# Pacing of the embedding gathers on the GpSimd queue: which gathers wait for one-hot progress and which for steps of the top layers

A Trainium2 kernel in raw Bass, reviewed for correctness before it was run.

## The reference

~~~python
import numpy as np
import jax
import jax.numpy as jnp
def _softmax(x, axis=-1):
    return jax.nn.softmax(x, axis=axis)
def _gelu(x):
    return jax.nn.gelu(x, approximate=True)
def _silu(x):
    return jax.nn.silu(x)
def _sigmoid(x):
    return jax.nn.sigmoid(x)
def _layernorm(x, axis=-1, eps=1e-05):
    m = jnp.mean(x, axis=axis, keepdims=True)
    v = jnp.var(x, axis=axis, keepdims=True)
    return (x - m) / jnp.sqrt(v + eps)
def _scatter_add(tgt, idx, src, axis=0):
    return tgt.at[idx].add(src)
def _segment_sum(src, seg, n):
    return jax.ops.segment_sum(src, seg, n)
kernel_name = 'mk_dlrm_tower_d1_rec_r8_5a60a1'
def setup_inputs(seed: int=0):
    np.random.seed(seed)
    _w = jnp.asarray
    def _rec_inputs():
        import jax
        import jax.numpy as jnp
        _tk = jax.random.key(seed)
        ids = jnp.stack([jax.random.randint(jax.random.fold_in(_tk, 200 + f), (512,), 0, v, jnp.int32) for f, v in enumerate([1250, 12500, 1000, 1000, 1250, 1250, 1000, 1000, 1000, 12500, 125000, 12500, 1250, 12500, 12500, 12500, 1250, 12500, 12500, 1000, 1250, 1000, 1250, 1000, 1250, 1000])], axis=1)
        tbl_0 = 0.05 * jax.random.normal(jax.random.fold_in(_tk, 500 + 0), (1250, 128), jnp.float32)
        tbl_1 = 0.05 * jax.random.normal(jax.random.fold_in(_tk, 500 + 1), (12500, 128), jnp.float32)
        tbl_2 = 0.05 * jax.random.normal(jax.random.fold_in(_tk, 500 + 2), (1000, 128), jnp.float32)
        tbl_3 = 0.05 * jax.random.normal(jax.random.fold_in(_tk, 500 + 3), (1000, 128), jnp.float32)
        tbl_4 = 0.05 * jax.random.normal(jax.random.fold_in(_tk, 500 + 4), (1250, 128), jnp.float32)
        tbl_5 = 0.05 * jax.random.normal(jax.random.fold_in(_tk, 500 + 5), (1250, 128), jnp.float32)
        tbl_6 = 0.05 * jax.random.normal(jax.random.fold_in(_tk, 500 + 6), (1000, 128), jnp.float32)
        tbl_7 = 0.05 * jax.random.normal(jax.random.fold_in(_tk, 500 + 7), (1000, 128), jnp.float32)
        tbl_8 = 0.05 * jax.random.normal(jax.random.fold_in(_tk, 500 + 8), (1000, 128), jnp.float32)
        tbl_9 = 0.05 * jax.random.normal(jax.random.fold_in(_tk, 500 + 9), (12500, 128), jnp.float32)
        tbl_10 = 0.05 * jax.random.normal(jax.random.fold_in(_tk, 500 + 10), (125000, 128), jnp.float32)
        tbl_11 = 0.05 * jax.random.normal(jax.random.fold_in(_tk, 500 + 11), (12500, 128), jnp.float32)
        tbl_12 = 0.05 * jax.random.normal(jax.random.fold_in(_tk, 500 + 12), (1250, 128), jnp.float32)
        tbl_13 = 0.05 * jax.random.normal(jax.random.fold_in(_tk, 500 + 13), (12500, 128), jnp.float32)
        tbl_14 = 0.05 * jax.random.normal(jax.random.fold_in(_tk, 500 + 14), (12500, 128), jnp.float32)
        tbl_15 = 0.05 * jax.random.normal(jax.random.fold_in(_tk, 500 + 15), (12500, 128), jnp.float32)
        tbl_16 = 0.05 * jax.random.normal(jax.random.fold_in(_tk, 500 + 16), (1250, 128), jnp.float32)
        tbl_17 = 0.05 * jax.random.normal(jax.random.fold_in(_tk, 500 + 17), (12500, 128), jnp.float32)
        tbl_18 = 0.05 * jax.random.normal(jax.random.fold_in(_tk, 500 + 18), (12500, 128), jnp.float32)
        tbl_19 = 0.05 * jax.random.normal(jax.random.fold_in(_tk, 500 + 19), (1000, 128), jnp.float32)
        tbl_20 = 0.05 * jax.random.normal(jax.random.fold_in(_tk, 500 + 20), (1250, 128), jnp.float32)
        tbl_21 = 0.05 * jax.random.normal(jax.random.fold_in(_tk, 500 + 21), (1000, 128), jnp.float32)
        tbl_22 = 0.05 * jax.random.normal(jax.random.fold_in(_tk, 500 + 22), (1250, 128), jnp.float32)
        tbl_23 = 0.05 * jax.random.normal(jax.random.fold_in(_tk, 500 + 23), (1000, 128), jnp.float32)
        tbl_24 = 0.05 * jax.random.normal(jax.random.fold_in(_tk, 500 + 24), (1250, 128), jnp.float32)
        tbl_25 = 0.05 * jax.random.normal(jax.random.fold_in(_tk, 500 + 25), (1000, 128), jnp.float32)
        _rk = jax.random.fold_in(_tk, 7)
        r_dense_proj = -0.000520686 + 1.00062 * jax.random.normal(jax.random.fold_in(_rk, 101), (512, 128), jnp.float32)
        W_top1 = 0.0405887 * jax.random.normal(jax.random.fold_in(_tk, 801), (607, 512), jnp.float32)
        W_top2 = 0.0441942 * jax.random.normal(jax.random.fold_in(_tk, 802), (512, 256), jnp.float32)
        W_top3 = 0.0625 * jax.random.normal(jax.random.fold_in(_tk, 803), (256, 1), jnp.float32)
        b_top1 = jnp.zeros((512,), jnp.float32)
        b_top2 = jnp.zeros((256,), jnp.float32)
        return (r_dense_proj, ids, tbl_0, tbl_1, tbl_2, tbl_3, tbl_4, tbl_5, tbl_6, tbl_7, tbl_8, tbl_9, tbl_10, tbl_11, tbl_12, tbl_13, tbl_14, tbl_15, tbl_16, tbl_17, tbl_18, tbl_19, tbl_20, tbl_21, tbl_22, tbl_23, tbl_24, tbl_25, W_top1, b_top1, W_top2, b_top2, W_top3)
    r_dense_proj, ids, tbl_0, tbl_1, tbl_2, tbl_3, tbl_4, tbl_5, tbl_6, tbl_7, tbl_8, tbl_9, tbl_10, tbl_11, tbl_12, tbl_13, tbl_14, tbl_15, tbl_16, tbl_17, tbl_18, tbl_19, tbl_20, tbl_21, tbl_22, tbl_23, tbl_24, tbl_25, W_top1, b_top1, W_top2, b_top2, W_top3 = _rec_inputs()
    def _L0_rec_setup():
        import jax, jax.numpy as jnp
        import numpy as np
        key = jax.random.key(seed)
        k1, k2 = jax.random.split(key)
        B, N_SPARSE, D = (2048, 26, 128)
        dense_proj = jax.random.normal(k1, (B, D), dtype=jnp.float32)
        sparse_embs = jax.random.normal(k2, (B, N_SPARSE, D), dtype=jnp.float32)
        return {'dense_proj': dense_proj, 'sparse_embs': sparse_embs}
    _L0_rec_all = _L0_rec_setup()
    _L0_rec_in = {k: v for k, v in _L0_rec_all.items() if k in ()}
    del _L0_rec_all
    return {'r_dense_proj': r_dense_proj, 'ids': ids, 'tbl_0': tbl_0, 'tbl_1': tbl_1, 'tbl_2': tbl_2, 'tbl_3': tbl_3, 'tbl_4': tbl_4, 'tbl_5': tbl_5, 'tbl_6': tbl_6, 'tbl_7': tbl_7, 'tbl_8': tbl_8, 'tbl_9': tbl_9, 'tbl_10': tbl_10, 'tbl_11': tbl_11, 'tbl_12': tbl_12, 'tbl_13': tbl_13, 'tbl_14': tbl_14, 'tbl_15': tbl_15, 'tbl_16': tbl_16, 'tbl_17': tbl_17, 'tbl_18': tbl_18, 'tbl_19': tbl_19, 'tbl_20': tbl_20, 'tbl_21': tbl_21, 'tbl_22': tbl_22, 'tbl_23': tbl_23, 'tbl_24': tbl_24, 'tbl_25': tbl_25, 'W_top1': W_top1, 'b_top1': b_top1, 'W_top2': W_top2, 'b_top2': b_top2, 'W_top3': W_top3}
def reference(r_dense_proj, ids, tbl_0, tbl_1, tbl_2, tbl_3, tbl_4, tbl_5, tbl_6, tbl_7, tbl_8, tbl_9, tbl_10, tbl_11, tbl_12, tbl_13, tbl_14, tbl_15, tbl_16, tbl_17, tbl_18, tbl_19, tbl_20, tbl_21, tbl_22, tbl_23, tbl_24, tbl_25, W_top1, b_top1, W_top2, b_top2, W_top3):
    import jax
    import jax.numpy as jnp
    def _L0_rec_ref(dense_proj, sparse_embs):
        import jax, jax.numpy as jnp
        import numpy as np
        all_vecs = jnp.concatenate([dense_proj[:, None, :], sparse_embs], axis=1)
        n = all_vecs.shape[1]
        interactions = jnp.einsum('bnd,bmd->bnm', all_vecs, all_vecs)
        rows, cols = np.triu_indices(n, k=1)
        interact_flat = interactions[:, rows, cols]
        return jnp.concatenate([dense_proj, interact_flat], axis=1)
    e = jnp.stack([tbl_0[ids[:, 0]], tbl_1[ids[:, 1]], tbl_2[ids[:, 2]], tbl_3[ids[:, 3]], tbl_4[ids[:, 4]], tbl_5[ids[:, 5]], tbl_6[ids[:, 6]], tbl_7[ids[:, 7]], tbl_8[ids[:, 8]], tbl_9[ids[:, 9]], tbl_10[ids[:, 10]], tbl_11[ids[:, 11]], tbl_12[ids[:, 12]], tbl_13[ids[:, 13]], tbl_14[ids[:, 14]], tbl_15[ids[:, 15]], tbl_16[ids[:, 16]], tbl_17[ids[:, 17]], tbl_18[ids[:, 18]], tbl_19[ids[:, 19]], tbl_20[ids[:, 20]], tbl_21[ids[:, 21]], tbl_22[ids[:, 22]], tbl_23[ids[:, 23]], tbl_24[ids[:, 24]], tbl_25[ids[:, 25]]], axis=1)
    z = _L0_rec_ref(r_dense_proj, e)
    z = z.reshape(z.shape[0], -1)
    h = jnp.concatenate([z, r_dense_proj], axis=1)
    h = jnp.maximum(h @ W_top1 + b_top1, 0.0)
    h = jnp.maximum(h @ W_top2 + b_top2, 0.0)
    y = h @ W_top3
    return y
_drawn_inputs = setup_inputs
def setup_inputs(seed=0):
    import zlib
    import numpy as np
    out = dict(_drawn_inputs(seed))
    spreads = {'b_top1': (0.0, 0.1), 'b_top2': (0.0, 0.1)}
    factors = {}
    for name, (base, spread) in spreads.items():
        noise = np.random.default_rng([zlib.crc32(name.encode()), seed]).standard_normal(out[name].shape)
        drawn = base * np.exp(spread * noise) if base else spread * noise
        out[name] = jnp.asarray(drawn.astype(out[name].dtype))
    for name, factor in factors.items():
        out[name] = (out[name] * factor).astype(out[name].dtype)
    return out
~~~

## The kernel before

This version passed the check below.

~~~python
from contextlib import ExitStack
import concourse.bass as bass
from concourse import mybir
F32 = mybir.dt.float32
F32R = mybir.dt.float32r
I32 = mybir.dt.int32
I16 = mybir.dt.int16
ALU = mybir.AluOpType
ACT = mybir.ActivationFunctionType
P = 128
TILES = 4
D = 128
FEATURES = 26
VECS = FEATURES + 1
NPAIRS = VECS * (VECS - 1) // 2
S = 4
QUAD = P // S
GROUPS = P // S
UNIT = 8
UNITS = GROUPS // UNIT
GBANKS = 2
HID1, HID2 = 512, 256
HP = 125
ROUNDS = [[2], [3], [6], [7, 8], [19, 21], [23, 25], [0, 4], [5]]
NK = [8, 8, 8, 8, 8, 8, 10, 10]
NR = len(ROUNDS)
WIDE = 2
ONEHOT = [f for fs in ROUNDS for f in fs]
FIRST_OF = [sum(len(fs) for fs in ROUNDS[:r]) for r in range(NR)]
NH = len(ONEHOT)
MAXK = max(NK)
GATHERED = [f for f in range(FEATURES) if f not in ONEHOT]
BATCHES = [GATHERED[0:4], GATHERED[4:8], GATHERED[8:11], GATHERED[11:14]]
NB = len(BATCHES)
MAXB = max(len(b) for b in BATCHES)
PIECE = 2
FIRST_PIECES = 2
PIECES = [(r, i) for r in range(NR) for i in range(NK[r] // PIECE)]
TSLOTS = 3
PSLOTS = 3
HOTS = PIECE * PSLOTS
GSLOTS = 8
NG = len(GATHERED)
AFTER_HOT = {n: 2 * n - 3 if n < 12 else 21 + (15 * (n - 12)) // 11 for n in range(4, 45)}
W1_AFTER_HOT = [42, 46, 50]
DENSE_W1_AFTER_HOT = 54
W2_AFTER_HOT = 60
IN_LAYER1 = {45: 0, 50: 1}
IN_LAYER2 = {48: 0, 54: 1}
FBANKS = 4
WARM_UPS = 16
SLOT_OF = [0] + [f + 1 for f in GATHERED] + [f + 1 for f in ONEHOT]
FIRST_GATHERED = 1
FIRST_HOT = 1 + len(GATHERED)
HALF = VECS // 2
PAIR_COLS = HALF + 1
THIRDS = 3
THIRD = VECS // THIRDS
KROWS = THIRD * PAIR_COLS
def order_of_work():
    def gram(t, *units):
        return [("gram", t, u) for u in units]
    def batch(t, i):
        return [("batch", t, i)]
    def hot(r):
        return [("hot", r)]
    out = hot(0) + hot(1) + hot(2) + batch(0, 0) + hot(3) + [("dense",)] + batch(0, 1) + hot(4)
    out += batch(0, 2) + batch(0, 3) + hot(5) + batch(1, 0) + hot(6) + batch(1, 1) + batch(1, 2)
    out += hot(7) + batch(1, 3) + batch(2, 0) + gram(0, 0, 1) + batch(2, 1) + gram(0, 2, 3) + batch(2, 2)
    out += gram(1, 0) + [("turn", 0)] + gram(1, 1) + [("l1", 0)] + gram(1, 2) + [("h1t", 0)] + batch(2, 3)
    out += gram(1, 3) + [("l2", 0)] + gram(2, 0) + [("turn", 1)] + batch(3, 0) + gram(2, 1) + [("l1", 1)]
    out += gram(2, 2) + [("h1t", 1)] + batch(3, 1) + gram(2, 3) + [("l2", 1)] + batch(3, 2)
    out += [("turn", 2), ("l1", 2)] + batch(3, 3) + gram(3, 0) + [("h1t", 2)] + gram(3, 1, 2, 3)
    out += [("l2", 2), ("turn", 3), ("l1", 3), ("h1t", 3), ("l2", 3)]
    return out
STEPS = order_of_work()
FILLS = []
for step in STEPS:
    if step[0] == "hot":
        FILLS += [("fill", FIRST_OF[step[1]] + k) for k in range(len(ROUNDS[step[1]]))]
    elif step[0] in ("dense", "batch"):
        FILLS.append(step)
FILL_OF = {s: i for i, s in enumerate(FILLS)}
assert sorted(FILLS) == sorted([("dense",)] + [("fill", o) for o in range(NH)]
                               + [("batch", t, i) for t in range(TILES) for i in range(NB)])
LAST_FILL = [max(i for i, s in enumerate(FILLS) if s[0] != "batch" or s[1] == t) for t in range(TILES)]
BY_DVE = [i >= FILL_OF["batch", 2, 0] for i in range(len(FILLS))]
L2_BANK = FBANKS - 1
LAST_HOT = FILL_OF["fill", NH - 1]
FREED = [b for b in [(LAST_HOT + 1 + k) % FBANKS for k in range(FBANKS)] if b != L2_BANK]
BANK_OF = [i % FBANKS if i <= LAST_HOT else FREED[(i - LAST_HOT - 1) % len(FREED)] for i in range(len(FILLS))]
FORMER = [max([j for j in range(i) if BANK_OF[j] == BANK_OF[i]], default=None) for i in range(len(FILLS))]
LAST_IN_L2 = max(i for i in range(len(FILLS)) if BANK_OF[i] == L2_BANK)
LANDS = [16 * sum(len(BATCHES[m % NB]) for m in range(n % GSLOTS, n + 1, GSLOTS)) for n in range(TILES * NB)]
def piece(r, i):
    return PIECES.index((r, i))
BC_LANDS = [16 * (r // TSLOTS + 1) for r in range(NR)]
TABLE_LANDS = [32 * sum(len(ROUNDS[m]) for m in range(r % TSLOTS, r + 1, TSLOTS)) for r in range(NR)]
def build(nc, ins, out):
    tables = [ins[f"tbl_{f}"] for f in range(FEATURES)]
    W1, W2 = ins["W_top1"], ins["W_top2"]
    assert all(tables[f].shape[0] == HP * NK[r] for r in range(NR) for f in ROUNDS[r])
    with ExitStack() as ctx:
        def sb(name, shape, dt):
            return ctx.enter_context(nc.sbuf_tensor(name, shape, dt))
        def sem(name):
            return ctx.enter_context(nc.semaphore(name))
        vec = sb("vec", [P, TILES, P, QUAD], F32)
        gathered = sb("gathered", [P, GSLOTS, MAXB, D], F32)
        dense = sb("dense", [P, TILES, D], F32)
        dense_t = sb("dense_t", [P, TILES, P], F32)
        ids_sb = sb("ids_sb", [P, TILES, FEATURES], I32)
        ident = sb("ident", [P, P], F32)
        row_id8_i = sb("row_id8_i", [P, 8], I32)
        row_id8 = sb("row_id8", [P, 8], F32)
        row_id10_i = sb("row_id10_i", [P, 10], I32)
        row_id10 = sb("row_id10", [P, 10], F32)
        tab_raw = sb("tab_raw", [P, TSLOTS, WIDE, MAXK * D], F32)
        ids_bc = sb("ids_bc", [P, TSLOTS, WIDE, TILES * P], I16)
        tab_hi = sb("tab_hi", [P, PSLOTS, WIDE, PIECE * D], F32R)
        tab_lo = sb("tab_lo", [P, PSLOTS, WIDE, PIECE * D], F32R)
        hot = sb("hot", [P, HOTS, WIDE, TILES * P], F32R)
        w1_raw = sb("w1_raw", [P, THIRDS, HID1], F32)
        w1_hi = sb("w1_hi", [P, THIRDS, HID1], F32R)
        w1_lo = sb("w1_lo", [P, THIRDS, HID1], F32R)
        w1_dense = sb("w1_dense", [P, HID1], F32)
        w1_second = sb("w1_second", [P, HID1], F32)
        w2_raw = sb("w2_raw", [P, 4, HID2], F32)
        b2_raw = sb("b2_raw", [2, HID2], F32)
        b2_hi = sb("b2_hi", [2, HID2], F32R)
        b2_halves = sb("b2_halves", [2, HID2], F32R)
        ones = sb("ones", [2, P], F32R)
        w3_bc = sb("w3_bc", [P, HID2], F32)
        second = sb("second", [P, PAIR_COLS], I32)
        pairs = sb("pairs", [P, 2, PAIR_COLS, GROUPS], F32)
        by_sample = sb("by_sample", [P, 2, QUAD, PAIR_COLS], F32)
        turned_hi = sb("turned_hi", [P, 2, THIRDS, P], F32R)
        turned_lo = sb("turned_lo", [P, 2, THIRDS, P], F32R)
        h1 = sb("h1", [P, HID1], F32)
        h1t_hi = sb("h1t_hi", [P, 4, P], F32R)
        y = sb("y", [P, TILES], F32)
        fill_ps = ctx.enter_context(nc.psum_tensor("fill_ps", [P, FBANKS, 512], F32))
        gram_ps = ctx.enter_context(nc.psum_tensor("gram_ps", [P, GBANKS, 512], F32))
        l1_ps = ctx.enter_context(nc.psum_tensor("l1_ps", [P, HID1], F32))
        turn_ps = ctx.enter_context(nc.psum_tensor("turn_ps", [P, 4, P], F32))
        w2_hi = hot[:, 0, :, :].rearrange("p w (k n) -> p (w k) n", n=HID2)
        w2_lo = hot[:, 1, :, :].rearrange("p w (k n) -> p (w k) n", n=HID2)
        h1t_lo = hot[:, 2, 0, :].rearrange("p (k q) -> p k q", q=P)
        l2_out = fill_ps[:, L2_BANK, 0:HID2]
        ids_landed = sem("ids_landed")
        dense_landed = sem("dense_landed")
        w1_landed = [sem(f"w1_landed{k}") for k in range(THIRDS)]
        dense_w1_landed = sem("dense_w1_landed")
        w2_landed = sem("w2_landed")
        w3_landed = sem("w3_landed")
        b2_landed = sem("b2_landed")
        second_landed = sem("second_landed")
        first_pieces_landed = [sem(f"first_pieces_landed{i}") for i in range(FIRST_PIECES)]
        table_landed = [sem(f"table_landed{i}") for i in range(TSLOTS)]
        bc_landed = [sem(f"bc_landed{i}") for i in range(TSLOTS)]
        batch_landed = [sem(f"batch_landed{i}") for i in range(GSLOTS)]
        ident_zeroed = sem("ident_zeroed")
        ident_made = sem("ident_made")
        row_ids_made = sem("row_ids_made")
        row_ids_cast = sem("row_ids_cast")
        pads_zeroed = sem("pads_zeroed")
        pairs_zeroed = sem("pairs_zeroed")
        bias_rows_set = sem("bias_rows_set")
        ones_set = sem("ones_set")
        tab_hi_made = sem("tab_hi_made")
        tab_lo_made = sem("tab_lo_made")
        hot_made = sem("hot_made")
        piece_used = sem("piece_used")
        fill_made = sem("fill_made")
        dense_turned = sem("dense_turned")
        fill_copied_act = sem("fill_copied_act")
        fill_copied_dve = sem("fill_copied_dve")
        gram_made = sem("gram_made")
        first_taken = sem("first_taken")
        second_taken = sem("second_taken")
        by_sample_made = sem("by_sample_made")
        turned = sem("turned")
        turned_hi_made = sem("turned_hi_made")
        turned_lo_made = sem("turned_lo_made")
        w1_summed = sem("w1_summed")
        w1_hi_made = sem("w1_hi_made")
        w1_lo_made = sem("w1_lo_made")
        l1_made = sem("l1_made")
        h1_made = sem("h1_made")
        h1t_made = sem("h1t_made")
        h1t_hi_made = sem("h1t_hi_made")
        h1t_lo_made = sem("h1t_lo_made")
        w2_hi_made = sem("w2_hi_made")
        w2_lo_made = sem("w2_lo_made")
        b2_hi_made = sem("b2_hi_made")
        b2_lo_made = sem("b2_lo_made")
        b2_halves_made = sem("b2_halves_made")
        l2_made = sem("l2_made")
        y_made = sem("y_made")
        out_written = sem("out_written")
        def fill_copy(copy, step, bank):
            src = fill_ps[:, bank, :]
            if step[0] == "fill":
                return copy(vec[:, :, :, FIRST_HOT + step[1]].rearrange("p t (g s) -> p t g s", s=S),
                            src.rearrange("p (s g t) -> p t g s", t=TILES, s=S))
            if step[0] == "dense":
                return copy(vec[:, :, :, 0].rearrange("p t (g s) -> p t g s", s=S),
                            src.rearrange("p (t s g) -> p t g s", t=TILES, s=S))
            n = len(BATCHES[step[2]])
            first = FIRST_GATHERED + sum(len(b) for b in BATCHES[:step[2]])
            return copy(vec[:, step[1], :, first:first + n].rearrange("p (g s) n -> p g s n", s=S),
                        src[:, 0:n * P].rearrange("p (n s g) -> p g s n", n=n, s=S))
        def wait_copied(eng, i):
            n = sum(BY_DVE[:i + 1])
            eng.wait_ge(fill_copied_act, i + 1 - n)
            if n:
                eng.wait_ge(fill_copied_dve, n)
        def wait_piece_used(eng, c):
            r, i = PIECES[c]
            if i == NK[r] // PIECE - 1:
                eng.wait_ge(fill_made, FILL_OF["fill", FIRST_OF[r] + len(ROUNDS[r]) - 1] + 1)
            else:
                eng.wait_ge(piece_used, c + 1 - r)
        def gram_block(i, columns):
            return gram_ps[:, i % GBANKS, 0:UNIT * VECS].rearrange("p (g a) -> p a g", g=UNIT)[:, columns, :]
        def pair_block(t, u, columns):
            return pairs[:, t % 2, columns, UNIT * u:UNIT * (u + 1)]
        block = ctx.enter_context(nc.Block())
        @block.sync
        def _(sp):
            def load_tables(r):
                slot = r % TSLOTS
                if r >= TSLOTS:
                    sp.wait_ge(hot_made, PIECE * (piece(r - TSLOTS, 0) + NK[r - TSLOTS] // PIECE))
                n = len(ROUNDS[r])
                own_ids = ins["ids_hot"][FIRST_OF[r]:FIRST_OF[r] + n, :].rearrange("(o n) q -> o (n q)", o=1)
                sp.dma_start(ids_bc[:, slot, 0:n, :].rearrange("p n q -> p (n q)"),
                             own_ids.to_broadcast([P, n * TILES * P])).then_inc(bc_landed[slot], 16)
                if r >= TSLOTS:
                    sp.wait_ge(tab_lo_made, piece(r - TSLOTS, 0) + NK[r - TSLOTS] // PIECE)
                for k, f in enumerate(ROUNDS[r]):
                    src = tables[f].rearrange("(p k) d -> p (k d)", p=HP)
                    first = FIRST_PIECES * PIECE * D if r == 0 else 0
                    for a, b in ((0, 112), (112, HP)):
                        sp.dma_start(tab_raw[a:b, slot, k, first:NK[r] * D], src[a:b, first:]) \
                            .then_inc(table_landed[slot], 16)
            sp.dma_start(ids_sb[:], ins["ids"].rearrange("(q t) f -> q t f", t=TILES)).then_inc(ids_landed, 16)
            for r in range(NR):
                load_tables(r)
                if r == TSLOTS:
                    sp.dma_start(dense[:], ins["r_dense_proj"].rearrange("(q t) d -> q t d", t=TILES)) \
                        .then_inc(dense_landed, 16)
            for k in range(THIRDS):
                sp.wait_ge(hot_made, W1_AFTER_HOT[k])
                sp.dma_start(w1_raw[:, k, :], ins["w1_pairs"][k]).then_inc(w1_landed[k], 16)
            sp.wait_ge(hot_made, DENSE_W1_AFTER_HOT)
            sp.dma_start(w1_dense[:], W1[0:D, :]).then_inc(dense_w1_landed, 16)
            sp.dma_start(w1_second[:], W1[D + NPAIRS:D + NPAIRS + D, :]).then_inc(dense_w1_landed, 16)
            sp.wait_ge(hot_made, W2_AFTER_HOT)
            sp.dma_start(second[:], ins["second"]).then_inc(second_landed, 16)
            sp.dma_start(w2_raw[:], W2.rearrange("(k p) n -> p k n", p=P)).then_inc(w2_landed, 16)
            sp.dma_start(b2_raw[:], ins["b_top2"].rearrange("(a n) -> a n", a=1).to_broadcast([2, HID2])) \
                .then_inc(b2_landed, 16)
            sp.dma_start(w3_bc[:], ins["W_top3"].rearrange("n o -> o n").to_broadcast([P, HID2])) \
                .then_inc(w3_landed, 16)
            sp.wait_ge(y_made, TILES)
            sp.dma_start(out.rearrange("(q t) o -> q (t o)", t=TILES), y[:]).then_inc(out_written, 16)
            sp.wait_ge(out_written, 16)
        @block.gpsimd
        def _(pool):
            nc.gpsimd.iota(row_id8_i[:], pattern=[[1, 8]], base=0, channel_multiplier=8).then_inc(row_ids_made, 1)
            nc.gpsimd.iota(row_id10_i[:], pattern=[[1, 10]], base=0, channel_multiplier=10) \
                .then_inc(row_ids_made, 1)
            nc.gpsimd.memset(ident[:], 0.0).then_inc(ident_zeroed, 1)
            pool.wait_ge(ident_zeroed, 1)
            nc.gpsimd.affine_select(out=ident[:], in_=ident[:], compare_op=ALU.not_equal, fill=1.0, base=0,
                                    pattern=[[-1, P]], channel_multiplier=1).then_inc(ident_made, 1)
            pool.wait_ge(ident_made, 1)
            nc.gpsimd.memset(turned_hi[96:P, :, :, :].bitcast(F32), 1.0).then_inc(bias_rows_set, 1)
            pool.wait_ge(bias_rows_set, 1)
            nc.gpsimd.memset(turned_lo[96:P, :, :, :].bitcast(F32), 0.0).then_inc(bias_rows_set, 1)
            nc.gpsimd.memset(ones[:].bitcast(F32), 1.0).then_inc(ones_set, 1)
            pool.wait_ge(bias_rows_set, 2)
            pool.wait_ge(ids_landed, 16)
            for t in range(TILES):
                for i in range(NB):
                    n = t * NB + i
                    if n >= GSLOTS:
                        pool.wait_ge(fill_made, FILL_OF["batch", (n - GSLOTS) // NB, (n - GSLOTS) % NB] + 1)
                    for j, f in enumerate(BATCHES[i]):
                        number = NG * t + GATHERED.index(f)
                        if number in AFTER_HOT:
                            pool.wait_ge(hot_made, AFTER_HOT[number])
                        if number in IN_LAYER1:
                            pool.wait_ge(turned, IN_LAYER1[number] + 1)
                        if number in IN_LAYER2:
                            pool.wait_ge(h1t_made, IN_LAYER2[number] + 1)
                        pool.indirect_dma_start(
                            out=gathered[:, n % GSLOTS, j, :], out_offset=None, in_=tables[f],
                            in_offset=bass.IndirectOffsetOnAxis(ap=ids_sb[:, t, f:f + 1], axis=0),
                        ).then_inc(batch_landed[n % GSLOTS], 16)
        @block.scalar
        def _(act):
            src = tables[ONEHOT[0]].rearrange("(p k) d -> p (k d)", p=HP)
            for i in range(FIRST_PIECES):
                rows = slice(PIECE * D * i, PIECE * D * (i + 1))
                for a, b in ((0, 112), (112, HP)):
                    act.dma_start(tab_raw[a:b, 0, 0, rows], src[a:b, rows]).then_inc(first_pieces_landed[i], 16)
            def split_piece(c):
                r, i = PIECES[c]
                if r == 0 and i < FIRST_PIECES:
                    act.wait_ge(first_pieces_landed[i], 32)
                elif i == (FIRST_PIECES if r == 0 else 0):
                    act.wait_ge(table_landed[r % TSLOTS], TABLE_LANDS[r])
                if c >= PSLOTS:
                    wait_piece_used(act, c - PSLOTS)
                n = len(ROUNDS[r])
                nc.scalar.copy(tab_hi[0:HP, c % PSLOTS, 0:n, :],
                               tab_raw[0:HP, r % TSLOTS, 0:n, PIECE * D * i:PIECE * D * (i + 1)]) \
                    .then_inc(tab_hi_made, 1)
            def split_w1(k):
                act.wait_ge(w1_landed[k], 16)
                nc.scalar.copy(w1_hi[:, k, :], w1_raw[:, k, :]).then_inc(w1_hi_made, 1)
            def copy_fill(i):
                act.wait_ge(fill_made, i + 1)
                if FILLS[i] == ("dense",):
                    nc.scalar.copy(dense_t[:], fill_ps[:, BANK_OF[i], :].rearrange("p (t q) -> p t q", t=TILES)) \
                        .then_inc(dense_turned, 1)
                fill_copy(nc.scalar.copy, FILLS[i], BANK_OF[i]).then_inc(fill_copied_act, 1)
            for c in range(PSLOTS):
                split_piece(c)
            for step in STEPS:
                kind = step[0]
                if kind == "hot":
                    r = step[1]
                    for i in range(NK[r] // PIECE - 1):
                        if piece(r, i) + PSLOTS < len(PIECES):
                            split_piece(piece(r, i) + PSLOTS)
                    if r == NR - 1:
                        for k in range(1, THIRDS):
                            split_w1(k)
                    for k in range(len(ROUNDS[r])):
                        if not BY_DVE[FILL_OF["fill", FIRST_OF[r] + k]]:
                            copy_fill(FILL_OF["fill", FIRST_OF[r] + k])
                    if piece(r, NK[r] // PIECE - 1) + PSLOTS < len(PIECES):
                        split_piece(piece(r, NK[r] // PIECE - 1) + PSLOTS)
                    if r == NR - 2:
                        split_w1(0)
                elif step in FILL_OF and not BY_DVE[FILL_OF[step]]:
                    copy_fill(FILL_OF[step])
                elif kind == "gram":
                    _, t, u = step
                    i = UNITS * t + u
                    act.wait_ge(gram_made, i + 1)
                    if i == 0:
                        act.wait_ge(pairs_zeroed, 1)
                    if t >= 2 and u == 0:
                        act.wait_ge(by_sample_made, t - 1)
                    nc.scalar.copy(pair_block(t, u, slice(0, PAIR_COLS)), gram_block(i, slice(HALF, VECS))) \
                        .then_inc(first_taken, 1)
                    if i == UNITS - 1:
                        act.wait_ge(w2_landed, 16)
                        nc.scalar.copy(w2_hi, w2_raw[:]).then_inc(w2_hi_made, 1)
                        act.wait_ge(b2_landed, 16)
                        nc.scalar.copy(b2_hi[:], b2_raw[:]).then_inc(b2_hi_made, 1)
                elif kind == "turn":
                    t = step[1]
                    act.wait_ge(turned, t + 1)
                    if t == 0:
                        act.wait_ge(bias_rows_set, 2)
                    if t >= 2:
                        act.wait_ge(l1_made, t - 1)
                    nc.scalar.copy(turned_hi[0:KROWS, t % 2, :, :], turn_ps[0:KROWS, 0:THIRDS, :]) \
                        .then_inc(turned_hi_made, 1)
                elif kind == "l1":
                    t = step[1]
                    act.wait_ge(l1_made, t + 1)
                    if t >= 1:
                        act.wait_ge(h1t_made, t)
                    nc.scalar.activation(h1[:], l1_ps[:], ACT.Relu).then_inc(h1_made, 1)
                elif kind == "h1t":
                    t = step[1]
                    act.wait_ge(h1t_made, t + 1)
                    if t >= 1:
                        act.wait_ge(l2_made, t)
                    nc.scalar.copy(h1t_hi[:], turn_ps[:]).then_inc(h1t_hi_made, 1)
        @block.vector
        def _(dve):
            dve.wait_ge(row_ids_made, 2)
            nc.vector.tensor_copy(row_id8[:], row_id8_i[:]).then_inc(row_ids_cast, 1)
            nc.vector.tensor_copy(row_id10[:], row_id10_i[:]).then_inc(row_ids_cast, 1)
            nc.vector.memset(vec[:, :, :, VECS:QUAD], 0.0).then_inc(pads_zeroed, 1)
            nc.vector.memset(pairs[:], 0.0).then_inc(pairs_zeroed, 1)
            dve.wait_ge(row_ids_cast, 2)
            for c, (r, i) in enumerate(PIECES):
                row_id, n, slot = row_id8 if NK[r] == 8 else row_id10, len(ROUNDS[r]), r % TSLOTS
                if i == 0:
                    dve.wait_ge(bc_landed[slot], BC_LANDS[r])
                if c >= PSLOTS:
                    wait_piece_used(dve, c - PSLOTS)
                for k in range(PIECE):
                    j = PIECE * i + k
                    nc.vector.tensor_scalar(hot[0:HP, (PIECE * c + k) % HOTS, 0:n, :], ids_bc[0:HP, slot, 0:n, :],
                                            row_id[0:HP, j:j + 1], None, ALU.is_equal).then_inc(hot_made, 1)
                dve.wait_ge(tab_hi_made, c + 1)
                nc.vector.tensor_tensor(tab_lo[0:HP, c % PSLOTS, 0:n, :],
                                        tab_raw[0:HP, slot, 0:n, PIECE * D * i:PIECE * D * (i + 1)],
                                        tab_hi[0:HP, c % PSLOTS, 0:n, :].bitcast(F32), ALU.subtract) \
                    .then_inc(tab_lo_made, 1)
            dve.wait_ge(dense_w1_landed, 32)
            nc.vector.tensor_tensor(w1_dense[:], w1_dense[:], w1_second[:], ALU.add).then_inc(w1_summed, 1)
            for k in range(THIRDS):
                dve.wait_ge(w1_hi_made, k + 1)
                nc.vector.tensor_tensor(w1_lo[:, k, :], w1_raw[:, k, :], w1_hi[:, k, :].bitcast(F32),
                                        ALU.subtract).then_inc(w1_lo_made, 1)
            dve.wait_ge(second_landed, 16)
            for step in STEPS:
                kind = step[0]
                if step in FILL_OF and BY_DVE[FILL_OF[step]]:
                    i = FILL_OF[step]
                    dve.wait_ge(fill_made, i + 1)
                    fill_copy(nc.vector.tensor_copy, step, BANK_OF[i]).then_inc(fill_copied_dve, 1)
                elif kind == "gram":
                    _, t, u = step
                    i = UNITS * t + u
                    dve.wait_ge(first_taken, i + 1)
                    nc.vector.copy_predicated(pair_block(t, u, slice(0, HALF)),
                                              second[:, 0:HALF].unsqueeze(2).to_broadcast([P, HALF, UNIT]),
                                              gram_block(i, slice(0, HALF))).then_inc(second_taken, 1)
                    if u == UNITS - 1:
                        dve.wait_ge(second_taken, i + 1)
                        if t >= 2:
                            dve.wait_ge(turned, t - 1)
                        nc.vector.transpose(by_sample[:, t % 2, :, :].rearrange("p n a -> p a n"),
                                            pairs[:, t % 2, :, :]) \
                            .then_inc(by_sample_made, 1)
                elif kind == "turn":
                    t = step[1]
                    dve.wait_ge(turned_hi_made, t + 1)
                    if t == 0:
                        dve.wait_ge(bias_rows_set, 2)
                    if t >= 2:
                        dve.wait_ge(l1_made, t - 1)
                    nc.vector.tensor_tensor(turned_lo[0:KROWS, t % 2, :, :], turn_ps[0:KROWS, 0:THIRDS, :],
                                            turned_hi[0:KROWS, t % 2, :, :].bitcast(F32), ALU.subtract) \
                        .then_inc(turned_lo_made, 1)
                    if t == 0:
                        dve.wait_ge(w2_hi_made, 1)
                        nc.vector.tensor_tensor(w2_lo, w2_raw[:], w2_hi.bitcast(F32), ALU.subtract) \
                            .then_inc(w2_lo_made, 1)
                        dve.wait_ge(b2_hi_made, 1)
                        nc.vector.tensor_tensor(b2_halves[:], b2_raw[:], b2_hi[:].bitcast(F32), ALU.subtract) \
                            .then_inc(b2_lo_made, 1)
                        dve.wait_ge(b2_lo_made, 1)
                        nc.vector.tensor_copy(b2_halves[0:1, :], b2_hi[0:1, :].bitcast(F32)) \
                            .then_inc(b2_halves_made, 1)
                elif kind == "h1t":
                    t = step[1]
                    dve.wait_ge(h1t_hi_made, t + 1)
                    if t >= 1:
                        dve.wait_ge(l2_made, t)
                    nc.vector.tensor_tensor(h1t_lo, turn_ps[:], h1t_hi[:].bitcast(F32), ALU.subtract) \
                        .then_inc(h1t_lo_made, 1)
                elif kind == "l2":
                    t = step[1]
                    dve.wait_ge(l2_made, t + 1)
                    if t == 0:
                        dve.wait_ge(w3_landed, 16)
                    nc.vector.scalar_tensor_tensor(out=l2_out, in0=l2_out, scalar=0.0,
                                                   in1=w3_bc[:], op0=ALU.max, op1=ALU.mult,
                                                   accum_out=y[:, t:t + 1]).then_inc(y_made, 1)
        @block.tensor
        def _(pe):
            pe.wait_ge(ident_made, 1)
            for _ in range(WARM_UPS):
                nc.tensor.transpose(turn_ps[:, 0, :], ident[:], ident[:])
            for step in STEPS:
                kind = step[0]
                if kind == "hot":
                    r = step[1]
                    n, fills = len(ROUNDS[r]), [FILL_OF["fill", FIRST_OF[r] + k] for k in range(len(ROUNDS[r]))]
                    for i in range(NK[r] // PIECE):
                        c, last_piece = piece(r, i), i == NK[r] // PIECE - 1
                        for f in range(n):
                            if i == 0 and FORMER[fills[f]] is not None:
                                wait_copied(pe, FORMER[fills[f]])
                            into = fill_ps[:, BANK_OF[fills[f]], :]
                            if f == 0:
                                pe.wait_ge(tab_hi_made, c + 1)
                            for k in range(PIECE):
                                if f == 0:
                                    pe.wait_ge(hot_made, PIECE * c + k + 1)
                                nc.tensor.matmul(into, tab_hi[0:HP, c % PSLOTS, f, k * D:(k + 1) * D],
                                                 hot[0:HP, (PIECE * c + k) % HOTS, f, :],
                                                 start=(i == 0 and k == 0), stop=False)
                            if f == 0:
                                pe.wait_ge(tab_lo_made, c + 1)
                            for k in range(PIECE):
                                used = nc.tensor.matmul(into, tab_lo[0:HP, c % PSLOTS, f, k * D:(k + 1) * D],
                                                        hot[0:HP, (PIECE * c + k) % HOTS, f, :],
                                                        start=False, stop=(last_piece and k == PIECE - 1))
                            if last_piece:
                                used.then_inc(fill_made, 1)
                            elif f == n - 1:
                                used.then_inc(piece_used, 1)
                elif kind in ("dense", "batch"):
                    i = FILL_OF[step]
                    into = fill_ps[:, BANK_OF[i], :]
                    if FORMER[i] is not None:
                        wait_copied(pe, FORMER[i])
                    if kind == "dense":
                        pe.wait_ge(dense_landed, 16)
                        vectors = [dense[:, t, :] for t in range(TILES)]
                    else:
                        n = step[1] * NB + step[2]
                        pe.wait_ge(batch_landed[n % GSLOTS], LANDS[n])
                        vectors = [gathered[:, n % GSLOTS, j, :] for j in range(len(BATCHES[step[2]]))]
                    for j, v in enumerate(vectors):
                        last = nc.tensor.transpose(into[:, j * P:(j + 1) * P], v, ident[:])
                    last.then_inc(fill_made, 1)
                elif kind == "gram":
                    _, t, u = step
                    i = UNITS * t + u
                    if i == 0:
                        pe.wait_ge(pads_zeroed, 1)
                    if u == 0:
                        wait_copied(pe, LAST_FILL[t])
                    if i >= GBANKS:
                        pe.wait_ge(second_taken, i - GBANKS + 1)
                    for g in range(UNIT):
                        for s in range(S):
                            own = vec[:, t, S * (UNIT * u + g) + s, :]
                            last = nc.tensor.matmul(
                                gram_ps[QUAD * s:QUAD * (s + 1), i % GBANKS, g * VECS:(g + 1) * VECS],
                                own, own[:, 0:VECS], start=True, stop=True)
                    last.then_inc(gram_made, 1)
                elif kind == "turn":
                    t = step[1]
                    pe.wait_ge(by_sample_made, t + 1)
                    if t >= 1:
                        pe.wait_ge(h1t_lo_made, t)
                    for k in range(THIRDS):
                        last = nc.tensor.transpose(turn_ps[0:KROWS, k, :],
                                                   by_sample[:, t % 2, THIRD * k:THIRD * (k + 1), :]
                                                   .rearrange("p n a -> p (n a)"), ident[:])
                    last.then_inc(turned, 1)
                elif kind == "l1":
                    t = step[1]
                    if t == 0:
                        pe.wait_ge(w1_summed, 1)
                        pe.wait_ge(dense_turned, 1)
                        pe.wait_ge(w1_hi_made, THIRDS)
                        pe.wait_ge(w1_lo_made, THIRDS)
                    else:
                        pe.wait_ge(h1_made, t)
                    nc.tensor.matmul(l1_ps[:], dense_t[:, t, :], w1_dense[:], start=True, stop=False)
                    pe.wait_ge(turned_hi_made, t + 1)
                    for k in range(THIRDS):
                        nc.tensor.matmul(l1_ps[:], turned_hi[:, t % 2, k, :], w1_hi[:, k, :], start=False, stop=False)
                        nc.tensor.matmul(l1_ps[:], turned_hi[:, t % 2, k, :], w1_lo[:, k, :], start=False, stop=False)
                    pe.wait_ge(turned_lo_made, t + 1)
                    for k in range(THIRDS):
                        last = nc.tensor.matmul(l1_ps[:], turned_lo[:, t % 2, k, :], w1_hi[:, k, :], start=False,
                                                stop=(k == THIRDS - 1))
                    last.then_inc(l1_made, 1)
                elif kind == "h1t":
                    t = step[1]
                    pe.wait_ge(h1_made, t + 1)
                    pe.wait_ge(turned_lo_made, t + 1)
                    for k in range(4):
                        last = nc.tensor.transpose(turn_ps[:, k, :], h1[:, k * P:(k + 1) * P], ident[:])
                    last.then_inc(h1t_made, 1)
                elif kind == "l2":
                    t = step[1]
                    if t == 0:
                        pe.wait_ge(ones_set, 1)
                        pe.wait_ge(b2_halves_made, 1)
                        pe.wait_ge(w2_hi_made, 1)
                        pe.wait_ge(w2_lo_made, 1)
                        wait_copied(pe, LAST_IN_L2)
                    else:
                        pe.wait_ge(y_made, t)
                    nc.tensor.matmul(l2_out, ones[:], b2_halves[:], start=True, stop=False)
                    pe.wait_ge(h1t_hi_made, t + 1)
                    for k in range(4):
                        nc.tensor.matmul(l2_out, h1t_hi[:, k, :], w2_hi[:, k, :], start=False, stop=False)
                        nc.tensor.matmul(l2_out, h1t_hi[:, k, :], w2_lo[:, k, :], start=False, stop=False)
                    pe.wait_ge(h1t_lo_made, t + 1)
                    for k in range(4):
                        last = nc.tensor.matmul(l2_out, h1t_lo[:, k, :], w2_hi[:, k, :], start=False,
                                                stop=(k == 3))
                    last.then_inc(l2_made, 1)
def takes_second(n, k):
    return k < HALF and k < n <= k + HALF
def second_columns(np):
    own = np.zeros((QUAD, PAIR_COLS), np.int32)
    for n in range(VECS):
        for k in range(PAIR_COLS):
            own[n, k] = takes_second(n, k)
    return np.tile(own, (S, 1))
def pair_rows(np, w1, b1):
    laid = np.zeros((THIRDS, P, w1.shape[1]), w1.dtype)
    row_of = {}
    for m in range(VECS):
        for n in range(m + 1, VECS):
            row_of[m, n] = D + len(row_of)
    for n in range(VECS):
        for k in range(PAIR_COLS):
            m = k if takes_second(n, k) else k + HALF
            if 1 <= (n - m) % VECS <= HALF:
                a, b = sorted((SLOT_OF[m], SLOT_OF[n]))
                laid[n // THIRD, PAIR_COLS * (n % THIRD) + k] = w1[row_of.pop((a, b))]
    assert not row_of
    laid[0, KROWS] = b1
    return laid
def kernel(**inputs):
    import numpy as np
    import concourse.bacc as bacc
    from concourse.bass_utils import run_bass_kernel_spmd as run
    nc = bacc.Bacc("TRN2", target_bir_lowering=False, num_devices=1)
    arrays, aps = {}, {}
    laid_out = {name: np.ascontiguousarray(a) for name, a in inputs.items()}
    laid_out["ids_hot"] = np.ascontiguousarray(laid_out["ids"].view(np.int16)[:, [2 * f for f in ONEHOT]].T)
    laid_out["w1_pairs"] = pair_rows(np, laid_out["W_top1"], laid_out["b_top1"])
    laid_out["second"] = second_columns(np)
    for name, a in laid_out.items():
        arrays[f"in_{name}"] = a
        aps[name] = nc.dram_tensor(f"in_{name}", a.shape, mybir.dt.from_np(a.dtype), kind="ExternalInput").ap()
    out = nc.dram_tensor("out_y", (TILES * P, 1), F32, kind="ExternalOutput").ap()
    build(nc, aps, out)
    r = run(nc, [arrays], core_ids=[0])
    return r.results[0]["out_y"]
~~~

## The change

The kernel spreads 56 indirect gathers over time so that they do not compete with table and weight loads. The change keeps the one-hot pacing only for gathers 4 to 11 and lets gathers 12 to 41 go as soon as their slot is free. The last tile's gathers, 42 to 55, are tied to the first two tiles' `turn` and `h1t` steps at new points, so that their traffic falls in the layer phases. The arithmetic, the buffers and the slot waits stay as they were.

~~~diff
--- before.py
+++ after.py
@@ -40,14 +40,14 @@
 PSLOTS = 3
 HOTS = PIECE * PSLOTS
 GSLOTS = 8
 NG = len(GATHERED)
-AFTER_HOT = {n: 2 * n - 3 if n < 12 else 21 + (15 * (n - 12)) // 11 for n in range(4, 45)}
+AFTER_HOT = {n: 2 * n - 3 for n in range(4, 12)}
 W1_AFTER_HOT = [42, 46, 50]
 DENSE_W1_AFTER_HOT = 54
 W2_AFTER_HOT = 60
-IN_LAYER1 = {45: 0, 50: 1}
-IN_LAYER2 = {48: 0, 54: 1}
+IN_LAYER1 = {42: 0, 48: 1}
+IN_LAYER2 = {46: 0, 53: 1}
 FBANKS = 4
 WARM_UPS = 16
 SLOT_OF = [0] + [f + 1 for f in GATHERED] + [f + 1 for f in ONEHOT]
 FIRST_GATHERED = 1
~~~

## The check

The check is the build for the chip, then a run in the instruction-level simulator with its race detector on. The run must end, and the outputs must be finite and agree with the reference within bounds. The ways it can end:

A. it passes
B. a data race: two accesses to the same memory (SBUF, PSUM or DRAM) that nothing orders, a PSUM bank conflict among them
C. a semaphore race: a wait that different increments can meet, or an increment or clear that is not ordered with a wait and can change what the wait sees
D. deadlock or hang: instructions wait on each other for ever, whether the build finds the cycle, the simulator stops, or the run times out
E. NaN or inf turns up in an output or on the way
F. wrong values: finite, but they differ from the reference by more than the check allows
G. a read of memory that was never written or still holds another tile's data, or an access out of bounds
H. the build refuses the kernel: no space, an operand or instruction that the hardware rules do not allow, or a check of the builder such as low-precision accumulation
I. the chip stops the program with an error

## The review, before the run

Only three dictionaries change, and only the GpSimd block reads them. With 12 one-hot features, `GATHERED` has 14, so `NG` is 14. The batches hold 4, 4, 3 and 3, and gather numbers run from 0 to 55.

**Reuse of `gathered` slots (highest risk).** Gathers 12 to 41 lose their `hot_made` waits. The question is whether those waits protected a slot.
- Batches 0 to 7 (gathers 0 to 27) each take a fresh slot of eight.
- For `n >= GSLOTS` the code still runs `pool.wait_ge(fill_made, FILL_OF["batch", ...] + 1)` before the first gather of the batch.
- The fill positions are (0,0)=3, (0,1)=7, (0,2)=10, (0,3)=11, (1,0)=14, (1,1)=17, (1,2)=18, (1,3)=20. The waits are therefore 4, 8, 11, 12, 15, 18, 19 and 21.
- PE raises `fill_made` in exactly `FILLS` order, on the last transpose that reads the slot. Write after read is ordered without the pacing.

**Landing semaphores.** `batch_landed[n % GSLOTS]` is waited at `LANDS[n]`, the full total of all DMAs up to that use (64 then 128, or 48 then 96).
- The second use of a slot is issued only after PE has passed the first wait and raised `fill_made`. Its increments cannot satisfy the earlier wait.
- Partial completions of several DMAs cannot either, because the wait asks for the full sum.

**Ordering lost through the removed waits.** A `hot_made` wait on Pool also ordered DVE before PE through `batch_landed`.
- PE waits on `hot_made` itself for every one-hot matmul. Gathers 12 and 13 belong to batch (0,3), which PE reaches after round 4, having waited for 40.
- Batches (1,3) and later follow round 7, where PE has waited for all 68. Nothing depended on the indirect path.

**Deadlock by the new waits.** Pool is in order, so each wait must be met by PE work that needs only lower-numbered gathers.
- Gather 42 opens batch (3,0) and waits `turned >= 1`. `("turn", 0)` follows batch (2,2) on PE, which needs gathers up to 38.
- Gather 46 opens batch (3,1) and waits `h1t_made >= 1`. `("h1t", 0)` precedes batch (2,3), so again 38 is enough.
- Gather 48 waits `turned >= 2`. `("turn", 1)` follows `gram(2, 0)`, whose `wait_copied(pe, LAST_FILL[2])` needs batch (2,3), gathers 39 to 41. Batch (3,0) comes after that turn.
- Gather 53 opens batch (3,3) and waits `h1t_made >= 2`. `("h1t", 1)` follows batch (3,0), gathers 42 to 45, and precedes batch (3,1).
- ACT and DVE walk the same `STEPS`, so their copies for those PE steps need no later gather.
- The slot wait for batch 12 (`fill_made >= 15`) is met before turn 0.
- Gathers 4 to 11 keep thresholds 5 to 19. Round 2's second piece makes hots 19 and 20, and it needs only round 1's piece 6 to be used. No gather is involved.

**Queue depth.** Up to 28 gathers can now be outstanding. Each moves 128 rows of 512 bytes, about 9 descriptors per engine and side, or about 252 for 28. The Trainium skill's "DMA: Bandwidth & Descriptors" puts the rings in an SBUF carveout over 16 partitions per side. Its SBUF page gives 16 KiB per partition. At 16 bytes each that is roughly 1024 descriptors per engine and side, so the ring is not close to full.

**Uninitialised or stale reads.** `pool.wait_ge(ids_landed, 16)` still stands before all gathers. The Pool memsets of `turned_hi`, `turned_lo` and `ones` precede the gathers and keep their semaphores.

**PSUM.** Bank reuse goes by `wait_copied`, `second_taken`, `h1_made`, `turned_lo_made`, `y_made` and `h1t_lo_made`. Issue timing on Pool does not enter into it.

**Numerics and build.** No operand, shape or instruction changes. Only the number and the values of waits on existing semaphores differ.

The place that deserves the least trust is gather 53 with `h1t_made >= 2`, since its producer does depend on a batch of the same tile. That batch is (3,0), issued at 42 to 45, so the chain closes.

Chances: A 94%, B 1.5%, C 0.5%, D 2%, E 0.3%, F 0.5%, G 0.4%, H 0.4%, I 0.4%.
Forecast: A

## The result

The version passed the check. It also gave the right result on a Trainium2 chip.

## An earlier try

An earlier version of this change deadlocked:

~~~text
DeadlockException: Deadlock detected!
simulate(): machine quiescent with 12 timeline(s) still parked — deadlock:
  core 0 I-111: parked on SemWait { wait: SyncWait { sync_type: semaphore, id: 163, ant_name: Some("y_made"), wait_mode: sem_ge_imm, wait_value: Some(4), wait_reg: None }, receive_overhead_ns: 0 }
  core 0 I-1749: parked on DeviceAcquire { device: Engine { engine: PE, component: WAIT_STAGE }, role: OTHER, parts: DeviceParts { mask: 65535, mode: 0 } }
  core 0 I-1749: parked on SemWait { wait: SyncWait { sync_type: semaphore, id: 124, ant_name: Some("batch_landed6"), wait_mode: sem_ge_imm, wait_value: Some(96), wait_reg: None }, receive_overhead_ns: 29 }
  core 0 I-1750: parked on DeviceAcquire { device: Engine { engine: PE, component: WAIT_STAGE }, role: OTHER, parts: DeviceParts { mask: 65535, mode: 0 } }
  core 0 I-1751: parked on DeviceAcquire { device: Engine { engine: PE, component: WAIT_STAGE }, role: OTHER, parts: DeviceParts { mask: 65535, mode: 0 } }
  core 0 I-1753: parked on DeviceAcquire { device: Engine { engine: PE, component: WAIT_STAGE }, role: OTHER, parts: DeviceParts { mask: 65535, mode: 0 } }
[cut]
~~~

From that version to this one:

~~~diff
--- before.py
+++ after.py
@@ -45,8 +45,8 @@
 W1_AFTER_HOT = [42, 46, 50]
 DENSE_W1_AFTER_HOT = 54
 W2_AFTER_HOT = 60
-IN_LAYER1 = {42: 0, 47: 1, 52: 2}
-IN_LAYER2 = {45: 0, 50: 1}
+IN_LAYER1 = {42: 0, 48: 1}
+IN_LAYER2 = {46: 0, 53: 1}
 FBANKS = 4
 WARM_UPS = 16
 SLOT_OF = [0] + [f + 1 for f in GATHERED] + [f + 1 for f in ONEHOT]
~~~

## Which parts matter

Each of these was run through the same check:

- the change without its part at lines 44 to 44 (from `AFTER_HOT = {n: 2 * n - 3 if n < 12 else 21 + (15 * (n - 12)) // 11 fo`) of the kernel before: passed the check
- the change without its part at lines 48 to 49 (from `IN_LAYER1 = {45: 0, 50: 1}`) of the kernel before: passed the check

## Why

The change touches only waits on the GpSimd queue, so two things decide it: whether the removed waits guarded a buffer, and whether each new wait is met by PE work that needs no later gather.

**Slot reuse.** Gathers 12 to 41 no longer wait on `hot_made`. What protects a slot of `gathered` is `pool.wait_ge(fill_made, FILL_OF["batch", (n - GSLOTS) // NB, (n - GSLOTS) % NB] + 1)`, which stands before the first gather of every batch with `n >= GSLOTS`. PE raises `fill_made` in `FILLS` order on the last transpose that reads the slot. Batch 8 therefore waits for 4 and batch 15 for 21, whatever the pacing does. The run with the old `AFTER_HOT` line passed, and so did the version with the new one. The dropped waits were pacing only.

**Landing counts.** PE waits for `LANDS[n]`, the full total up to that use. A slot's second gathers are issued only after PE has passed its first wait and raised `fill_made`, so they cannot satisfy that first wait.

**The new layer waits.** Pool and PE each run in order. A gather may wait only for a PE step that stands before the batch the gather belongs to. In tile 3, gathers 42 to 45 form batch (3,0), 46 to 49 form (3,1), 50 to 52 form (3,2), and 53 to 55 form (3,3).
- Gather 42 waits for turn 0 and gather 46 for h1t 0. Both steps stand before batch (2,3) in `STEPS`.
- Gather 48, in batch (3,1), waits for turn 1, which stands before batch (3,0).
- Gather 53, in batch (3,3), waits for h1t 1. That step stands after batch (3,0) and before batch (3,1), so PE reaches it with gathers up to 45.

**The earlier try shows the small slip.** It had `IN_LAYER1 = {42: 0, 47: 1, 52: 2}`. The tool shows PE parked on `batch_landed6` for 96. Slot 6 serves n = 6 and n = 14, and `LANDS[14]` is 16 * (3 + 3) = 96, so PE stood at batch (3,2).

In `STEPS` that batch closes one line, and `("turn", 2)` opens the next. Gather 52 is the last of batch (3,2), and its key made Pool wait for `turned >= 3`. PE waits for gather 52 to land. Pool holds that gather back until turn 2, which PE can reach only after batch (3,2).

The other keys of that try close. Gather 50 waited for h1t 1, which PE had passed before batch (3,1). The present version drops the turn 2 wait, and both of its remaining second waits are met before their own batch.

**The parts.** The run with the old `IN_LAYER1` and `IN_LAYER2` beside the new `AFTER_HOT` passed, and so did the run with the old `AFTER_HOT` beside the new layer waits, so neither part relies on the other to pass.

**Not settled.** The dump's Pool line lies in the cut part, so gather 52 as the holder comes from counting the code. That try differs from this version in several keys, and none was run alone. By the order of `STEPS`, a turn 2 wait placed at gather 53 would be met before batch (3,3); this was not run. No run above gives a time, so whether the new pacing is faster is not shown.

## On a chip

This version also gave the right result on a Trainium2 chip, so the simulator's pass is confirmed for that run. A simulator pass alone may leave open the load on the Pool queue: the Trainium skill's "Debugging Trainium Hangs" lists too many descriptors for the SBUF carveout as a cause of hangs, and more gathers may now be outstanding together. How close this kernel comes to that limit was estimated in the review and not measured in any run above.

## The review in hindsight

The forecast was right. The deciding step was the list under "Deadlock by the new waits", which set each gather's batch against the place of its `turn` or `h1t` step in `STEPS` and checked which gathers PE needs to get there. Applied to the earlier try, that test finds the fault at once: gather 52 belongs to batch (3,2), and turn 2 comes after it.

The runs also agree with the slot argument. The review rested it on the `fill_made` wait and not on the pacing, and both versions run with the new `AFTER_HOT` and without the turn 2 wait passed.

The place named as least trustworthy, gather 53, sits one number past the gather that hung the earlier try, but its own wait had room: batches (3,1) and (3,2) stand between h1t 1 and batch (3,3). Gathers 42 and 48 have one batch between the awaited step and their own.

One sentence is thinner than the rest: "ACT and DVE walk the same `STEPS`". DVE first runs its whole loop over `PIECES` and the `w1_lo` work. This is harmless because the steps that DVE serves after that loop, the `BY_DVE` fills from batch (2,0) on and the gram and layer steps, all stand after the last one-hot round, but the review did not say so.

## What to carry to other kernels

When an in-order queue gets a wait on another engine's progress, place the awaited step against the consumer of the delayed work in the other engine's program order. If the consumer comes first, the two hang, as gather 52 and turn 2 did in the earlier try. Count to the exact item, because the last member of one batch and the first of the next can fall on opposite sides of the awaited step. When pacing waits are removed, find the separate wait that guards the buffer's reuse and check its counts, as with `fill_made` here.
